# A change to a kernel

A Trainium2 kernel in raw Bass. Each change is traced through the code before it is run; then its result is given, and at the end why.

## The inputs

From the reference program:

~~~python
kernel_name = 'mk_flamingo_gated_d1_seqx_r4_957b65'
~~~

The reference program's inputs, by name, type and shape:

~~~text
x: float32 [4, 512, 512]
ctx_2048: float32 [4, 1601, 512]
g_xattn: float32 [1]
g_ffn: float32 [1]
L0_xattn_q_w: float32 [512, 512]
L0_xattn_q_b: float32 [512]
L0_xattn_k_w: float32 [512, 512]
L0_xattn_k_b: float32 [512]
L0_xattn_v_w: float32 [512, 512]
L0_xattn_v_b: float32 [512]
L0_xattn_k_img_w: float32 [512, 512]
L0_xattn_k_img_b: float32 [512]
L0_xattn_v_img_w: float32 [512, 512]
L0_xattn_v_img_b: float32 [512]
L0_xattn_o_w: float32 [512, 512]
L0_xattn_o_b: float32 [512]
L0_xattn_norm_q_w: float32 [512]
L0_xattn_norm_k_w: float32 [512]
L0_xattn_norm_k_img_w: float32 [512]
L0_ffn_w_gate: float32 [512, 8]
L0_ffn_w_gate_up: float32 [8, 512, 512]
L0_ffn_w_down: float32 [8, 256, 512]
L0_ffn_w_sh_gate_up: float32 [512, 2048]
L0_ffn_w_sh_down: float32 [1024, 512]
~~~

## The kernel

This version passes the check below. Parts that the changes do not touch are left out, as marked.

~~~python
import numpy as np
from contextlib import ExitStack
import concourse.bass as bass
from concourse import mybir
F32 = mybir.dt.float32
F32R = mybir.dt.float32r
U32 = mybir.dt.uint32
ACT = mybir.ActivationFunctionType
ALU = mybir.AluOpType
AX = mybir.AxisListType
NB = 4
D = 512
LQ = 512
NTXT, NIMG = 1344, 257
NK = NTXT + NIMG
NKP = NK + 1
NKT = 13
NCOL = NB * NK
NU = 51
SCALE = 1.0 / float(np.sqrt(np.float32(32.0)))
NE = 8
NG = 4 * NB
NT = 4 * NB
CAP = NB * LQ
NBLK = 2 * CAP // 256 + NE - 1
NCH = 26
# ... lines 27 to 31 left out
def program(nc, ap, ctx):
    pe, dve, act, pool, sp = nc.tensor, nc.vector, nc.scalar, nc.gpsimd, nc.sync
    def sem(name):
        return ctx.enter_context(nc.semaphore(name))
    def sb(stack, name, shape, dt):
        return stack.enter_context(nc.sbuf_tensor(name, shape, dt))
    def mm3(out, ah, al, bh, bl, first, last):
        pe.matmul(out, ah, bh, start=first, stop=False)
        pe.matmul(out, ah, bl, start=False, stop=False)
        return pe.matmul(out, al, bh, start=False, stop=last)
    ps = ctx.enter_context(nc.psum_tensor("ps", [128, 8, 512], F32))
    KHd = nc.dram_tensor("KHd", (D, NCOL), F32).ap()
    KLd = nc.dram_tensor("KLd", (D, NCOL), F32).ap()
    Vd = nc.dram_tensor("Vd", (NCOL, D), F32).ap()
    QHd = nc.dram_tensor("QHd", (NB, D, LQ), F32).ap()
    QLd = nc.dram_tensor("QLd", (NB, D, LQ), F32).ap()
    Xg = nc.dram_tensor("Xg", (NE * CAP, D), F32).ap()
    Yg = nc.dram_tensor("Yg", (256 * NBLK, D), F32).ap()
    ident = sb(ctx, "ident", [128, 128], F32)
    acc = sb(ctx, "acc", [128, NT, D], F32)
# ... lines 52 to 54 left out
    Kst = [sb(ctx, "Kst0", [128, 4, NKP], F32R)]
    Qst = [sb(ctx, "Qst0", [128, 4, LQ], F32R)]
    kflat = Kst[0][:].rearrange("p a b -> p (a b)")
# ... lines 58 to 67 left out
    s_wq, s_wt, s_wi = sem("s_wq"), [sem(f"s_wt{i}") for i in range(2)], [sem(f"s_wi{i}") for i in range(2)]
    s_bq, s_bt, s_bi = sem("s_bq"), sem("s_bt"), sem("s_bi")
    s_ob = sem("s_ob")
    s_ind = sem("s_ind")
    s_ctx = [sem(f"s_ctx{i}") for i in range(3)]
    s_qst = [sem(f"s_qst{i}") for i in range(2)]
    s_st = [sem(f"s_st{i}") for i in range(2)]
    s_v = [sem(f"s_v{i}") for i in range(2)]
    a_wh, d_wl, g_wl = sem("a_wh"), sem("d_wl"), sem("g_wl")
    d_bn = sem("d_bn")
    d_ln, a_lnrt, d_xn = sem("d_ln"), sem("a_lnrt"), sem("d_xn")
    p_mm, d_mm = sem("p_mm"), sem("d_mm")
    p_tr, a_tr, d_tr = sem("p_tr"), sem("a_tr"), sem("d_tr")
# ... lines 81 to 87 stand in the diff
    s_val = [sem(f"s_val{i}") for i in range(2)]
    s_mrow = [sem(f"s_mrow{i}") for i in range(2)]
    s_ind1, s_wo = sem("s_ind1"), sem("s_wo")
# ... lines 91 to 125 left out
    TEXT_AT = (0, NTXT, 2 * NTXT + NB * NIMG, 3 * NTXT + NB * NIMG)
    IMAGE_AT = [2 * NTXT + NIMG * b for b in range(NB)]
    def tile_at(u):
        return 128 * u if u < 30 else 128 * u - 124
    def tile_rows(u):
# ... lines 131 to 144 stand in the diff
    TR4 = 54
    def tr_bank(n):
# ... lines 147 to 149 left out
    def chunk_cols(n):
        u1 = min(2 * n + 1, NU - 1)
# ... lines 152 to 159 stand in the diff
        long = [(c, *x) for c in (0, 1) for x in blocks]
        short = [(c, *x) for c in (2, 3) for x in blocks]
        order = long[:8]
        for i in range(32):
            order.append(short[i])
            if i % 4 != 3:
                order.append(long[8 + i - i // 4])
# ... lines 167 to 169 left out
        return 64 + 65 * G + 4 * sum(x < G for x in (5, 9, 13))
    def head_rows(d, G, c0, c1):
# ... lines 172 to 183 stand in the diff
    aTl = sb(p2, "aTl", [128, 4, LQ], F32R)
    Woh = sb(p2, "Woh", [128, 4, D], F32R)
    Wol = sb(p2, "Wol", [128, 4, D], F32R)
    rt2 = sb(p2, "rt", [128, 2, D], F32)
    ot2 = sb(p2, "ot", [128, 2, D], F32)
    oi = sb(p2, "oi", [128, D], F32)
    si = sb(p2, "si", [128, D], F32)
    p2.close()
    p1r = ExitStack()
    wraw = sb(p1r, "wraw", [128, 2, 2, 2, 4, D], F32)
    sb(p1r, "between", [128, 4, D], F32)
    craw = sb(p1r, "craw", [128, 3, 4, 256], F32)
# ... lines 196 to 203 stand in the diff
    kf = sb(p1, "kf", [128, 3, D], F32)
    vf = sb(p1, "vf", [128, 2, D], F32)
    junk = sb(p1, "junk", [128, D], F32)
    sth = sb(p1, "sth", [128, 2, 4, 256], F32R)
    stl = sb(p1, "stl", [128, 2, 4, 256], F32R)
    lnst = sb(p1, "lnst", [128, NT, 4], F32)
    stq = sb(p1, "stq", [128, 4, 4], F32)
    stk = sb(p1, "stk", [128, 4, 4], F32)
    bst = sb(p1, "bst", [128, 8, 6], F32)
    Wqh, Wql = in_kst0(0, 4, D), in_kst0(2048, 4, D)
    qsh = kflat[:, 4096:5120].rearrange("p (s k n) -> p s k n", s=2, k=4)
    qsl = kflat[:, 5120:6144].rearrange("p (s k n) -> p s k n", s=2, k=4)
# ... lines 216 to 222 stand in the diff
        return W[:, 0 if of_image(u) else 1, kv, part]
    def all_projected(engine):
        engine.wait_ge(p_mm, NMM)
        engine.wait_ge(d_mm, NMM)
        engine.wait_ge(p_tr, NTR)
        engine.wait_ge(a_tr, NTR)
        engine.wait_ge(d_tr, NTR)
        engine.wait_ge(g_cl, NCH)
# ... lines 231 to 246 stand in the diff
    def sp_project():
        xv = ap["x"].rearrange("b (t p) d -> p (b t) d", p=128)
        def load_x(i, k0, k1):
            sp.dma_start(acc[:, k0:k1, :], xv[:, k0:k1, :]).then_inc(s_x[i], 16)
        def load_weight(dst, n, signal):
            sp.dma_start(dst, ap[n].rearrange("(k p) o -> p k o", p=128)).then_inc(signal, 16)
        def load_bias(signal, rows):
            for i, n in rows:
                sp.dma_start(bias[:, i, :], ap[n].partition_broadcast(128)).then_inc(signal, 16)
        def load_chunk(n):
            c0, c1 = chunk_cols(n)
            if n >= 3:
                sp.wait_ge(p_mm, chunk_done(n - 3))
            sp.dma_start(craw[:, n % 3, :, 0:c1 - c0], ap["ctxT"].rearrange("(k p) s -> p k s", p=128)[:, :, c0:c1]).then_inc(s_ctx[n % 3], 16)
        def store_queries(k):
            s, b, c0 = k % 2, k // 4, 128 * (k % 4)
            n = tr_no["q", k]
            sp.wait_ge(a_tr, n + 1)
            sp.wait_ge(d_tr, n + 1)
            for src, dst in ((qsh, QHd), (qsl, QLd)):
                sp.dma_start(dst[b].rearrange("(k p) s -> p k s", p=128)[:, :, c0:c0 + 128], src[:, s].bitcast(F32)).then_inc(s_qst[s], 16)
        def store_keys(n):
            c0, c1 = chunk_cols(n)
            t = tr_no["k", min(2 * n + 1, NU - 1)]
            sp.wait_ge(a_tr, t + 1)
            sp.wait_ge(d_tr, t + 1)
            for src, dst in ((sth, KHd), (stl, KLd)):
                sp.dma_start(dst.rearrange("(k p) s -> p k s", p=128)[:, :, c0:c1], src[:, n % 2, :, 0:c1 - c0].bitcast(F32)).then_inc(s_st[n % 2], 16)
        def store_values(u):
            sp.wait_ge(d_mm, mm_no["v", u] + 1)
            sp.dma_start(Vd[tile_at(u):tile_at(u) + tile_rows(u), :], vf[:tile_rows(u), u % 2, :]).then_inc(s_v[u % 2], 16)
        sp.dma_start(ident[:], ap["ident"]).then_inc(s_const, 16)
        load_x(0, 0, 1)
        sp.dma_start(gin[:, 0:1], ap["g_xattn"].partition_broadcast(128)).then_inc(s_const, 16)
        sp.dma_start(gin[:, 1:2], ap["g_ffn"].partition_broadcast(128)).then_inc(s_const, 16)
        load_weight(qraw, "q_wT", s_wq)
        load_x(1, 1, 4)
# ... lines 284 to 340 stand in the diff
            pe.wait_ge(a_tr, tr_before(n) + 1)
            pe.wait_ge(d_tr, tr_before(n) + 1)
        for g in range(4):
            ins = pe.transpose(ps[:, bank, 128 * g:128 * g + rows], src[:, 128 * g:128 * g + 128], ident[:rows, :rows])
        ins.then_inc(p_tr, 1)
    def pe_max_unit(G, m, r, bank):
        c, j, qt = ORDER_MAX[m]
        c0, c1 = CH[c]
        pe.matmul(ps[:, bank, 0:c1 - c0], Qst[G % 3][0:96, j, 128 * qt:128 * qt + 128], Kst[G % 2][0:96, j, c0:c1],
# ... lines 350 to 354 left out
    def pe_project():
        def x_across(k):
            pe.wait_ge(d_xn, k + 1)
            pe_transposed(xn[:, k % 2, :], 128, tr_no["x", k])
        def project(item, rows, ah, al, wh, wl):
            m = mm_no[item]
            if m >= 4:
                pe.wait_ge(d_mm, m - 3)
            for kk in range(4):
                ins = mm3(ps[:rows, 2 + m % 4, :], ah[:, kk, :], al[:, kk, :], wh[:, kk, :], wl[:, kk, :], kk == 0, kk == 3)
            ins.then_inc(p_mm, 1)
        def project_keys(u, kv):
            n, rows = u // 2, tile_rows(u)
            c0 = 128 * (u % 2)
            if kv == 0 and u % 2 == 0:
# ... lines 370 to 382 stand in the diff
                if ra == 0:
                    pe.wait_ge(s_key[0][0], 48)
                    pe.wait_ge(s_qry[0], 48)
                    pe.wait_ge(a_tr, TR4)
                    pe.wait_ge(d_tr, TR4)
# ... lines 388 to 391 left out
                pe_max_unit(0, ra, ra, ra % 2)
                ra += 1
# ... lines 394 to 406 stand in the diff
            if 0 <= u < NU:
                project_keys(u, 0)
            units(i, 0)
            if 0 <= i - 1 < NT:
                pe.wait_ge(d_qn, i)
                pe_transposed(qf[:, (i - 1) % 2, :], 128, tr_no["q", i - 1])
# ... lines 413 to 424 stand in the diff
    def act_transposed(hi, rows, n):
        act.wait_ge(p_tr, n + 1)
        v = ps[:, tr_bank(n), :].rearrange("p (g s) -> p g s", g=4)[:, :, 0:rows]
        act.activation(hi, v, ACT.Copy).then_inc(a_tr, 1)
    def act_project():
# ... lines 430 to 433 left out
        def weight_high(n, signal, hi, raw):
            act.wait_ge(signal, 16)
            act.activation(hi, raw, ACT.Copy).then_inc(a_wh, 1)
        def chunk_high(n):
            c0, c1 = chunk_cols(n)
            act.wait_ge(s_ctx[n % 3], 16 * (n // 3 + 1))
            if n >= 2:
                act.wait_ge(p_mm, chunk_done(n - 2))
            act.activation(ch[:, n % 2, :, 0:c1 - c0], craw[:, n % 3, :, 0:c1 - c0], ACT.Copy).then_inc(a_ch, 1)
        def x_high(k):
            if k >= 2:
                act.wait_ge(p_mm, mm_no["q", k - 2] + 1)
            act_transposed(xqh[:, k % 2], 128, tr_no["x", k])
# ... lines 447 to 453 stand in the diff
        def k_norm(u):
# ... lines 455 to 461 stand in the diff
        def q_high(k):
            if k >= 2:
                act.wait_ge(s_qst[k % 2], 32 * (k // 2))
            act_transposed(qsh[:, k % 2], 128, tr_no["q", k])
        def k_high(u):
            n, rows, c0 = u // 2, tile_rows(u), 128 * (u % 2)
            if u % 2 == 0 and n >= 2:
                act.wait_ge(s_st[n % 2], 32 * (n // 2))
            act_transposed(sth[:, n % 2, :, c0:c0 + rows], rows, tr_no["k", u])
# ... lines 471 to 482 stand in the diff
                weight_high(1, s_wt[0], W[:, 1, 0, 0], wraw[:, 1, 0, 1])
            if i in (1, 5):
# ... lines 485 to 513 stand in the diff
        dve.tensor_sub(lo, v, hi.bitcast(F32)).then_inc(d_tr, 1)
    def dve_negated(G, ra):
# ... lines 516 to 521 left out
        for k in range(2):
# ... lines 523 to 525 left out
            dve.scalar_tensor_tensor(mn[:, :, 2 * k + 1, :], m, -1.0, mn[:, :, 2 * k, :].bitcast(F32), ALU.mult, ALU.subtract).then_inc(d_mn, 1)
    def dve_max_unit(m, ra, bank):
        c, j, qt = ORDER_MAX[m]
        c0, c1 = CH[c]
        dve.wait_ge(p_ra, ra + 1)
        dve.reduce_max(mp[:, 4 * qt + j, c:c + 1], ps[:, bank, 0:c1 - c0], AX.X).then_inc(d_ra, 1)
# ... lines 532 to 538 left out
    def dve_project():
        def ln_stats(k):
            dve.wait_ge(s_x[(k >= 1) + (k >= 4) + (k >= 8)], 16)
            if k >= 8:
                dve.wait_ge(d_ln, LN_AT[(k - 8 >= 1) + (k - 8 >= 4)] - 2)
            dve.bn_stats(bst[:, k % 8, :], acc[:, k, :]).then_inc(d_bn, 1)
# ... lines 545 to 554 left out
        def centred(k):
            dve.wait_ge(d_ln, LN_AT[(k >= 1) + (k >= 4) + (k >= 8)])
            if k >= 2:
                dve.wait_ge(p_tr, tr_no["x", k - 2] + 1)
            dve.tensor_scalar(xn[:, k % 2, :], acc[:, k, :], lnst[:, k, 0:1], lnst[:, k, 2:3], ALU.subtract, ALU.mult).then_inc(d_xn, 1)
        def x_low(k):
            if k >= 2:
                dve.wait_ge(p_mm, mm_no["q", k - 2] + 1)
            dve_transposed(xql[:, k % 2], xqh[:, k % 2], 128, tr_no["x", k])
        def add_bias(out, item, rows, b):
            m = mm_no[item]
            dve.wait_ge(p_mm, m + 1)
            dve.tensor_tensor(out, ps[:rows, 2 + m % 4, :], bias[:rows, b, :], ALU.add).then_inc(d_mm, 1)
        def q_add(k):
            if k == 0:
                dve.wait_ge(s_bq, 32)
            if k >= 2:
                dve.wait_ge(p_tr, tr_no["q", k - 2] + 1)
            add_bias(qf[:, k % 2, :], ("q", k), 128, QB)
        def k_add(u):
            if u in (0, 21):
                dve.wait_ge(s_bi if u else s_bt, 48)
            if u >= 3:
                dve.wait_ge(p_tr, tr_no["k", u - 3] + 1)
            r = tile_rows(u)
            add_bias(kf[:r, u % 3, :], ("k", u), r, KIB if of_image(u) else KB)
        def v_add(u):
            if u >= 2:
                dve.wait_ge(s_v[u % 2], 16 * (u // 2))
            r = tile_rows(u)
            add_bias(vf[:r, u % 2, :], ("v", u), r, VIB if of_image(u) else VB)
        def q_variance(k):
            dve.wait_ge(a_sqq, k + 1)
            dve.tensor_scalar(stq[:, k % 4, 1:2], stq[:, k % 4, 0:1], 1.0 / D, 1e-6, ALU.mult, ALU.add).then_inc(d_varq, 1)
        def k_variance(u):
            r = tile_rows(u)
            dve.wait_ge(a_sqk, u + 1)
            dve.tensor_scalar(stk[:r, u % 4, 1:2], stk[:r, u % 4, 0:1], 1.0 / D, 1e-6, ALU.mult, ALU.add).then_inc(d_vark, 1)
        def q_scale(k):
# ... lines 594 to 596 left out
            dve.scalar_tensor_tensor(qf[:, k % 2, :], qf[:, k % 2, :], stq[:, k % 4, 3:4], bias[:, QNW, :], ALU.mult, ALU.mult).then_inc(d_qn, 1)
        def k_scale(u):
            r, nw = tile_rows(u), KINW if of_image(u) else KNW
# ... lines 600 to 602 left out
            dve.scalar_tensor_tensor(kf[:r, u % 3, :], kf[:r, u % 3, :], stk[:r, u % 4, 3:4], bias[:r, nw, :], ALU.mult, ALU.mult).then_inc(d_kn, 1)
        def q_low(k):
            if k >= 2:
                dve.wait_ge(s_qst[k % 2], 32 * (k // 2))
            dve_transposed(qsl[:, k % 2], qsh[:, k % 2], 128, tr_no["q", k])
        def k_low(u):
            n, rows, c0 = u // 2, tile_rows(u), 128 * (u % 2)
            if u % 2 == 0 and n >= 2:
# ... lines 611 to 632 stand in the diff
                if i + 3 == 4:
                    ln_finish(2)
                if i + 3 == 8:
                    ln_finish(3)
# ... lines 637 to 644 stand in the diff
                k_add(u)
            if i < NT:
                q_scale(i)
            units(i, 0)
            if 0 <= u < NU:
                k_variance(u)
            if 0 <= i - 1 < NT:
                q_low(i - 1)
            units(i, 1)
# ... lines 654 to 665 stand in the diff
                if k == 0:
                    dve.wait_ge(s_ob, 16)
                    dve.wait_ge(a_tg, 1)
                    dve.wait_ge(d_xn, 16)
# ... lines 670 to 686 stand in the diff
    pe_project()
    act_project()
    dve_project()
    pool_project()
    p1.close()
    guh, gul = [in_kst0(0, 4, 512)], [in_kst0(2048, 4, 512)]
    dnh, dnl = [in_kst0(4096, 2, 512)], [in_kst0(5120, 2, 512)]
    early = Vg[0][:, 0:8, :].rearrange("p a b -> p (a b)").rearrange("p (k n) -> p k n", k=2)
    ON_POOL = (0, 1, 2, 4, 6, 7, 8)
    BANKS_RA = (0, 1, 5)
    NSTEP = NKT * NG + 2
    LASTG = NKT * (NG - 1)
    def unit_plan(first):
        left, plan = 64, []
        for kt in range(NKT):
            q = -(-left // (11 - kt)) if first <= kt < 11 else 0
            left -= q
            places = []
            for n in range(7, 0, -1):
                places.append(-(-q // n))
# ... lines 707 to 713 stand in the diff
        return 14 * G + (kt + 1 if kt < 10 else kt + 2)
    def tot_no(G, kt):
        return 8 * G + {3: 1, 5: 2, 9: 3, 10: 6, 11: 7, 12: 8}[kt]
    def sum_no(G, kt):
# ... lines 718 to 739 stand in the diff
        load_values(1)
        for step in range(NSTEP):
            G, kt = divmod(step, NKT)
            pG = G - 1
            if kt == 12 and G + 1 < NG:
                store_mrow(G + 1)
            if kt == 1 and G >= 1 and pG + 2 < NG:
                sp.wait_ge(p_pv, pv_no(pG, 12))
                load_values(pG + 2)
            for i in range(3):
                if step == LASTG + 2 + 3 * i:
                    if i == 0:
                        sp.wait_ge(p_pv, pv_no(NG - 2, 12))
                        sp.wait_ge(p_sc, exp_no(NG - 2, 12, 3))
# ... lines 754 to 758 left out
            if kt == 5 and G < NG:
                sp.dma_start(Xg[1024 * G:1024 * G + 1024, :], ap["zeros"]).then_inc(s_zero, 16)
            if kt == 10 and G + 2 < NG:
                sp.wait_ge(p_sc, exp_no(G, 9, 3))
                load_keys(G + 2, 0)
            if kt == 12 and G + 2 < NG:
                sp.wait_ge(p_sc, exp_no(G, 12, 3))
                load_keys(G + 2, 1)
                if G + 3 < NG:
                    load_queries(G + 3)
    def pe_heads(bank, w, pt, p0, p1_, first, last):
        for j in range(4):
            ins = pe.matmul(ps[32 * j:32 * j + 32, bank, :], w(j), pt[p0:p1_, j, :], start=first, stop=last, tile_position=(p0, 32 * j))
        return ins
    def pe_project_tile(t, bank):
        for kk in range(4):
            ins = mm3(ps[:, bank, :], aTh[:, kk, 128 * t:128 * t + 128], aTl[:, kk, 128 * t:128 * t + 128],
                      Woh[:, kk, :], Wol[:, kk, :], kk == 0, kk == 3)
# ... lines 777 to 784 stand in the diff
                pe.wait_ge(d_ra, ra - 2)
            return BANKS_RA[(ra - 65) % 3]
# ... lines 787 to 797 left out
        def score(G, kt, j):
            s, m = G % 2, 128 if kt < 12 else 65
            e = exp_no(G, kt, j)
            if kt == 0 and j == 0:
                pe.wait_ge(s_key[s][0], 48 * (G // 2 + 1))
# ... lines 803 to 809 stand in the diff
                pe.wait_ge(s_key[s][1], 144 * (G // 2 + 1))
            if e > 3:
                pe.wait_ge(a_exp, e - 3)
            pe.matmul(ps[:m, 2 + (e - 1) % 3, :], Kst[s][0:100, j, 128 * kt:128 * kt + m], Qst[G % 3][0:100, j, :],
                      start=True, stop=True).then_inc(p_sc, 1)
        def weigh(G, kt, p0, p1_, first, last):
            s = G % 2
            if kt == 0:
# ... lines 818 to 823 stand in the diff
            pe_heads(6, lambda j: Vg[s][p0:p1_, kt, 32 * j:32 * j + 32], P[slot(G, kt)], p0, p1_, first, last).then_inc(p_pv, 1)
        def total(G, kt, p0, p1_, first, last):
# ... lines 826 to 830 left out
            if kt == 10 and first:
                pe.wait_ge(a_txt, 2 * G + 2)
            pe_heads(7, lambda j: ones[p0:p1_, :], P[slot(G, kt)], p0, p1_, first, last).then_inc(p_tot, 1)
        for step in range(NSTEP):
            G, kt = divmod(step, NKT)
            pG, pk = divmod(step - 2, NKT)
            late = step >= 2 and pk in (0, 10)
            more = G + 1 < NG
            plan = PLAN[G][kt] if more else [0] * 7
            at = sum(map(sum, PLAN[G][:kt])) if more else 0
            upto = [at + sum(plan[:i]) for i in range(8)]
            def place(i):
                units(G + 1, upto[i], plan[i])
            def weighing():
                if step >= 2:
                    weigh(pG, pk, 64 if pk == 10 else 0, 65 if pk == 12 else 128, pk in (0, 10), pk == 12)
                    if pk == 9:
                        pe.wait_ge(a_exp, exp_no(pG, 10, 3))
                        pe_heads(6, lambda j: Vg[pG % 2][0:64, 10, 32 * j:32 * j + 32], P[slot(pG, 10)], 0, 64, False, True).then_inc(p_pv, 1)
# ... lines 850 to 909 left out
        for t in range(4):
            pe.wait_ge(a_ath, NG + t)
# ... lines 912 to 918 left out
    def act_attend():
        act.wait_ge(p_mm, NMM)
# ... lines 921 to 932 left out
        def txt_totals(G):
# ... lines 934 to 938 left out
            act.activation(ot2[:, G % 2, :], ps[:, 6, :], ACT.Copy).then_inc(a_txt, 1)
            act.activation(rt2[:, G % 2, :], ps[:, 7, :], ACT.Copy).then_inc(a_txt, 1)
        def img_total(G):
# ... lines 942 to 944 left out
            act.activation(si[:], ps[:, 7, :], ACT.Copy).then_inc(a_si, 1)
        def split(G):
# ... lines 947 to 949 left out
            act.activation(aTh[:, G % 4, :], oi[:], ACT.Copy).then_inc(a_ath, 1)
        for step in range(NSTEP):
# ... lines 952 to 962 left out
            if step == 6:
                act.wait_ge(s_wo, 32)
                for i, src in enumerate((ot2, rt2)):
                    act.activation(Woh[:, 2 * i:2 * i + 2], src[:], ACT.Copy).then_inc(a_woh, 1)
            if kt == 0 and G >= 2 and G - 2 < NG - 1:
                split(G - 2)
            for i in range(3):
                if step == LASTG + 4 + 3 * i:
                    hi = guh[0][:, 2 * i:2 * i + 2] if i < 2 else dnh[0]
                    act.wait_ge(s_gu, 32 * (i + 1))
                    act.activation(hi, early, ACT.Copy).then_inc(a_early, 1)
# ... lines 974 to 976 left out
        for t in range(4):
            cs = slice(128 * t, 128 * t + 128)
            act.wait_ge(d_last, 7 * t + 6)
            act.activation(aTh[:, 3, cs], oi[:, cs], ACT.Copy).then_inc(a_ath, 1)
# ... lines 981 to 995 left out
    def dve_attend():
# ... lines 997 to 1006 left out
        for step in range(NSTEP):
# ... lines 1008 to 1039 left out
            for i in range(3):
                if step == LASTG + 4 + 3 * i:
                    hi, lo = (guh[0][:, 2 * i:2 * i + 2], gul[0][:, 2 * i:2 * i + 2]) if i < 2 else (dnh[0], dnl[0])
                    dve.wait_ge(a_early, i + 1)
                    dve.tensor_tensor(lo, early, hi.bitcast(F32), ALU.subtract).then_inc(d_early, 1)
# ... lines 1045 to 1047 left out
        G = NG - 1
# ... lines 1049 to 1054 left out
        for t in range(4):
# ... lines 1056 to 1065 left out
            dve.wait_ge(a_ath, NG + t)
            dve.tensor_tensor(aTl[:, 3, cs], oi[:, cs], aTh[:, 3, cs].bitcast(F32), ALU.subtract).then_inc(d_last, 1)
# ... lines 1068 to 1072 left out
    def pool_attend():
# ... lines 1074 to 1100 left out
        def split(G):
# ... lines 1102 to 1104 left out
            pool.tensor_tensor(aTl[:, G % 4, :], oi[:], aTh[:, G % 4, :].bitcast(F32), ALU.subtract).then_inc(g_atl, 1)
        for step in range(NSTEP):
# ... lines 1107 to 1111 left out
            if step == 6:
                for i, src in enumerate((ot2, rt2)):
                    k = slice(2 * i, 2 * i + 2)
                    pool.wait_ge(a_woh, i + 1)
                    pool.tensor_tensor(Wol[:, k], src[:], Woh[:, k].bitcast(F32), ALU.subtract).then_inc(g_wol, 1)
# ... lines 1117 to 1146 left out
    both = sb(p3, "both", [128, 4, NE], F32)
# ... lines 1148 to 1174 left out
    dnr.append(sb(p3b, "dnr1", [128, 2, 512], F32))
    xg = [sb(p3b, "xg0", [128, 2, D], F32)]
    sr = sb(p3b, "sr", [128, 2, 256], F32)
    xg.append(sb(p3b, "xg1", [128, 2, D], F32))
# ... lines 1179 to 1183 left out
    yr = sb(p3b, "yr", [128, 2, D], F32)
    hots = sb(p3b, "hots", [128, 2 * NT, NE], F32)
    yposf = sb(p3b, "yposf", [128, 2 * NT], F32)
    gat = sb(p3b, "gat", [128, 4, D], F32)
# ... lines 1188 to 1208 left out
    def dn_used(q):
        if q < 4:
            return p_dn, 8 * q + 8
        if q < TAIL:
            return p_y, 2 * (q - 4) + 2
# ... lines 1214 to 1220 stand in the diff
        return k - 3 if k < 8 else (6 if k == 8 else k - 1)
    def gathered(r):
# ... lines 1223 to 1295 left out
    def pe_ffn():
# ... lines 1297 to 1305 left out
        def gate_or_up(z, f, half):
            tb, q = tb_of(z), set_of(z)
            w, c0, i = q % 2, 256 * half + 128 * f, 2 * f + half
# ... lines 1309 to 1460 left out
    def act_ffn():
        act.wait_ge(d_rs, 8)
        act.wait_ge(g_atl, 15)
        def gu_high(q):
# ... lines 1465 to 1467 left out
            act.activation(guh[q % 2], gur[raw_slot(q)][:], ACT.Copy).then_inc(a_gu, 1)
        def dn_high(q):
# ... lines 1470 to 1472 left out
            act.activation(dnh[q % 2], dnr[raw_slot(q)][:], ACT.Copy).then_inc(a_dn, 1)
        def across(k):
            act.wait_ge(p_xt, k + 1)
            v = ps[:, across_bank(k), :].rearrange("p (g s) -> p g s", g=4)
            act.activation(xTh[k // 4][:, :, 128 * (k % 4):128 * (k % 4) + 128], v, ACT.Copy).then_inc(a_xt, 1)
        def products(z, f):
# ... lines 1479 to 1486 left out
            act.activation(ah[s][:, f, :], af[:, f, :], ACT.Copy).then_inc(a_ah, 1)
        def rows_high(j):
# ... lines 1489 to 1491 left out
            act.activation(xh[:, j % 2], ps[:, j % 2, :].rearrange("p (g s) -> p g s", g=4), ACT.Copy).then_inc(a_xh, 1)
# ... lines 1493 to 1497 left out
        def product_high(j):
# ... lines 1499 to 1501 left out
            act.activation(th[:, j % 2], ps[:, 6 + j % 2, 0:256].rearrange("p (g s) -> p g s", g=2), ACT.Copy).then_inc(a_th, 1)
# ... lines 1503 to 1505 left out
        act.activation(gth[:], gtr[:], ACT.Copy).then_inc(a_gt, 1)
# ... lines 1507 to 1543 left out
    def dve_ffn():
        dve.wait_ge(d_rs, 8)
        dve.wait_ge(g_atl, 15)
        def normed(k):
            if k >= 8:
                dve.wait_ge(s_scat[(k - 8) // 4], 128)
            dve.tensor_scalar(xn3[:, k % 8, :], acc[:, k, :], st3[:, k, 6:7], st3[:, k, 10:11], ALU.subtract, ALU.mult).then_inc(d_xn3, 1)
# ... lines 1551 to 1609 left out
        def place(tb):
            k0 = 4 * tb
            dve.wait_ge(p_pf, tb + 1)
            dve.tensor_tensor(rank[:], ps[:, 7, 64:96].rearrange("p (k e) -> p k e", k=4),
                              wide(EBASE.unsqueeze(1), [128, 4, NE]), ALU.add).then_inc(d_pos, 1)
            dve.wait_ge(d_pos, 4 * tb + 1)
            dve.tensor_tensor(hot[:], hot[:], wide(rank[:].unsqueeze(2), [128, 4, 2, NE]), ALU.mult).then_inc(d_pos, 1)
            dve.wait_ge(d_pos, 4 * tb + 2)
            dve.tensor_reduce(posf[:, k0:k0 + 4, :], hot[:], axis=AX.X, op=ALU.add).then_inc(d_pos, 1)
            dve.wait_ge(d_pos, 4 * tb + 3)
            dve.tensor_copy(pos[:, k0:k0 + 4, :], posf[:, k0:k0 + 4, :]).then_inc(d_pos, 1)
        def table():
            count, blocks, first = tab[:, 0, 0:NE], tab[:, 1, 0:NE], tab[:, 2, 0:NE]
            after, base, inner = tab[:, 3, :], tab[:, 4, :], tab[:, 5, :]
            w8 = tabw[:, 0:NE, :]
            dve.wait_ge(p_pf, 4)
            dve.tensor_copy(count, ps[:, 7, 128:136]).then_inc(d_tab, 1)
            dve.wait_ge(d_tab, 1)
            dve.tensor_tensor(w8, wide(count.unsqueeze(2), [128, NE, NE]), wide(STEPS.unsqueeze(1), [128, NE, NE]), ALU.is_gt).then_inc(d_tab, 1)
            dve.wait_ge(d_tab, 2)
            dve.tensor_reduce(blocks, w8, axis=AX.X, op=ALU.add).then_inc(d_tab, 1)
            dve.wait_ge(d_tab, 3)
            dve.tensor_tensor(w8, wide(blocks.unsqueeze(1), [128, NE, NE]), BELOW, ALU.mult).then_inc(d_tab, 1)
            dve.wait_ge(d_tab, 4)
            dve.tensor_reduce(first, w8, axis=AX.X, op=ALU.add).then_inc(d_tab, 1)
            dve.wait_ge(d_tab, 5)
            dve.tensor_tensor(tabw[:], wide(BLOCK.unsqueeze(2), [128, NBLK, NE]), wide(first.unsqueeze(1), [128, NBLK, NE]), ALU.is_ge).then_inc(d_tab, 1)
            dve.wait_ge(d_tab, 6)
            dve.tensor_reduce(after, tabw[:], axis=AX.X, op=ALU.add).then_inc(d_tab, 1)
            dve.wait_ge(d_tab, 7)
            dve.tensor_tensor(tabw[:], tabw[:], wide(first.unsqueeze(1), [128, NBLK, NE]), ALU.mult).then_inc(d_tab, 1)
            dve.wait_ge(d_tab, 8)
            dve.tensor_reduce(base, tabw[:], axis=AX.X, op=ALU.max).then_inc(d_tab, 1)
            dve.wait_ge(d_tab, 9)
            dve.tensor_tensor(inner, BLOCK, base, ALU.subtract).then_inc(d_tab, 1)
            dve.tensor_scalar(row_e[:], after[0:1], -1.0, None, ALU.add).then_inc(d_tab, 1)
            dve.wait_ge(d_tab, 10)
            dve.tensor_scalar(inner, inner, 7.0, -8.0, ALU.min, ALU.add).then_inc(d_tab, 1)
            dve.wait_ge(d_tab, 12)
            dve.scalar_tensor_tensor(row_r[:], after[0:1], 8.0, inner[0:1], ALU.mult, ALU.add).then_inc(d_tab, 1)
            dve.scalar_tensor_tensor(shift[:], first, 256.0, EBASE, ALU.mult, ALU.subtract).then_inc(d_tab, 1)
# ... lines 1651 to 1708 left out
        for z in range(8):
# ... lines 1710 to 1712 left out
            for f in range(2):
                for half in range(2):
                    i = 2 * f + half
                    if z in ROUTE_STEP and i < 2:
                        tb = ROUTE_STEP.index(z)
                        if i == 0:
                            route(tb)
                    for k in ACROSS.get((z, i), ()):
                        across(k)
# ... lines 1722 to 1735 stand in the diff
                rows_low(j + 1)
            rows_product(j)
# ... lines 1738 to 1757 left out
    def pool_ffn():
        pool.wait_ge(d_rs, 8)
        def gu_low(q):
            pool.wait_ge(a_gu, q)
            pool.tensor_tensor(gul[q % 2], gur[raw_slot(q)][:], guh[q % 2].bitcast(F32), ALU.subtract).then_inc(g_gu, 1)
        def dn_low(q):
            pool.wait_ge(a_dn, q)
            pool.tensor_tensor(dnl[q % 2], dnr[raw_slot(q)][:], dnh[q % 2].bitcast(F32), ALU.subtract).then_inc(g_dn, 1)
        def scatter(tb):
            if tb == 0:
                pool.wait_ge(s_zero, 16 * NG)
# ... lines 1769 to 1813 left out
def kernel(**inputs):
# ... lines 1815 to 1820 left out
    ind = np.zeros((4, NKP), np.float32)
# ... lines 1822 to 1852 left out
~~~

## The check

Each version is built for the chip and then run in the instruction-level simulator with its race detector on. The run must end, and the outputs must be finite and agree with the reference within bounds. A version can fail by a data race, a semaphore race, a deadlock, NaN or inf, wrong values, a read of memory that it has not written, or a refusal by the build. The simulator fills memory that was never written with NaN and refuses most reads of bytes that still belong to an earlier tile.

## Change 1, to the kernel above

~~~diff
--- before.py
+++ after.py
@@ -81,7 +81,7 @@
     a_sqq, d_varq, a_rtq, d_rcq, d_qn = sem("a_sqq"), sem("d_varq"), sem("a_rtq"), sem("d_rcq"), sem("d_qn")
     a_sqk, d_vark, a_rtk, d_rck, d_kn = sem("a_sqk"), sem("d_vark"), sem("a_rtk"), sem("d_rck"), sem("d_kn")
     a_ch, g_cl = sem("a_ch"), sem("g_cl")
-    a_ind = sem("a_ind")
+    g_ind = sem("g_ind")
     d_ob = sem("d_ob")
     s_key = [[sem(f"s_key{i}{j}") for j in range(2)] for i in range(2)]
     s_qry = [sem(f"s_qry{i}") for i in range(3)]
@@ -131,14 +131,15 @@
         return 4 if u == 29 else 128
     def of_image(u):
         return 21 <= u < 30
-    NIT = NU + 2
+    LAG = 3
+    NIT = NU + LAG + 1
     MM, TR = [], [("x", 0)]
     for i in range(NIT):
         MM += [("q", i)] if i < NT else []
-        MM += [("k", i - 1), ("v", i - 1)] if 0 <= i - 1 < NU else []
+        MM += [("k", i - LAG), ("v", i - LAG)] if 0 <= i - LAG < NU else []
         TR += [("x", i + 1)] if i + 1 < NT else []
         TR += [("q", i - 1)] if 0 <= i - 1 < NT else []
-        TR += [("k", i - 2)] if 0 <= i - 2 < NU else []
+        TR += [("k", i - LAG - 1)] if 0 <= i - LAG - 1 < NU else []
     NMM, NTR = len(MM), len(TR)
     mm_no = {x: n for n, x in enumerate(MM)}
     tr_no = {x: n for n, x in enumerate(TR)}
@@ -152,8 +153,8 @@
         return tile_at(2 * n), tile_at(u1) + tile_rows(u1)
     def chunk_done(n):
         return mm_no["v", min(2 * n + 1, NU - 1)] + 1
-    def units_behind(i):
-        return min(64, 3 * max(0, i - 26))
+    def units_behind(u):
+        return min(64, 3 * max(0, u - 25))
     CH = [(0, 512), (512, 1024), (1024, NTXT), (NTXT, NKP)]
     def max_order():
         blocks = [(j, qt) for j in range(4) for qt in range(4)]
@@ -172,12 +173,12 @@
         return d[128 * (G % 4):128 * (G % 4) + 128, c0:c1].rearrange("(j p) s -> p j s", p=32)
     p2 = ExitStack()
     Kst.append(sb(p2, "Kst1", [128, 4, NKP], F32R))
-    Vg1 = sb(p2, "Vg1", [128, NKT, 128], F32)
+    Vg = [sb(p2, "Vg0", [128, NKT, 128], F32)]
     ones = sb(p2, "ones", [128, 32], F32)
     P = [sb(p2, f"P{i}", [128, 4, LQ], F32) for i in range(4)]
     fill = sb(p2, "fill", [128, 88], F32)
     Qst.append(sb(p2, "Qst1", [128, 4, LQ], F32R))
-    Vg = [sb(p2, "Vg0", [128, NKT, 128], F32), Vg1]
+    Vg.append(sb(p2, "Vg1", [128, NKT, 128], F32))
     Qst.append(sb(p2, "Qst2", [128, 4, LQ], F32R))
     sacc = sb(p2, "sacc", [128, 4, LQ], F32)
     aTh = sb(p2, "aTh", [128, 4, LQ], F32R)
@@ -196,8 +197,8 @@
     p1r.close()
     p1 = ExitStack()
     W = sb(p1, "W", [128, 2, 2, 2, 4, D], F32R)
-    xn = sb(p1, "xn", [128, 2, D], F32)
-    qf = sb(p1, "qf", [128, 2, D], F32)
+    xq = sb(p1, "xq", [128, 4, D], F32)
+    xn, qf = xq[:, 0:2], xq[:, 2:4]
     cl = sb(p1, "cl", [128, 3, 4, 256], F32R)
     bias = sb(p1, "bias", [128, 8, D], F32)
     ch = sb(p1, "ch", [128, 2, 4, 256], F32R)
@@ -216,7 +217,7 @@
     qxflat = Qst[0][:].rearrange("p a b -> p (a b)")
     xqh = qxflat[:, 0:1024].rearrange("p (s k n) -> p s k n", s=2, k=4)
     xql = qxflat[:, 1024:2048].rearrange("p (s k n) -> p s k n", s=2, k=4)
-    xflat = xn[96:100].rearrange("p a b -> p (a b)")
+    indf = xq[96:100].rearrange("p a b -> p (a b)")[:, 0:NKP]
     obb = bias[:, QB, :]
     qraw = wraw[:, 0, 0, 1]
     def w_of(u, kv, part):
@@ -231,16 +232,26 @@
         for i in range(2):
             engine.wait_ge(s_st[i], 32 * (NCH // 2))
             engine.wait_ge(s_v[i], 16 * ((NU + 1 - i) // 2))
-    def load_keys(G, part):
+    def load_keys(G, part, rows=(0, 1, 2)):
         s, t0, i0 = G % 2, TEXT_AT[G // 4], IMAGE_AT[G // 4]
         pieces = [(0, 1280, t0)] if part == 0 else [(1280, NTXT, t0 + 1280), (NTXT, NK, i0), (NK, NKP, i0 + NIMG - 1)]
-        for p0, d in ((0, KHd), (32, KHd), (64, KLd)):
+        for r in rows:
+            p0, d = 32 * r, (KHd, KHd, KLd)[r]
             for c0, c1, at in pieces:
                 sp.dma_start(Kst[s][p0:p0 + 32, :, c0:c1].bitcast(F32), head_rows(d, G, at, at + c1 - c0),
                              allow_slow_non_contiguous=c1 - c0 == 1).then_inc(s_key[s][part], 16)
     def load_queries(G):
         for p0, d in ((0, QHd), (32, QLd), (64, QHd)):
             sp.dma_start(Qst[G % 3][p0:p0 + 32].bitcast(F32), head_rows(d[G // 4], G, 0, LQ)).then_inc(s_qry[G % 3], 16)
+    def load_values(G):
+        b, g, s = G // 4, G % 4, G % 2
+        rows = slice(128 * g, 128 * g + 128)
+        t0, i0 = TEXT_AT[b], IMAGE_AT[b]
+        sp.dma_start(Vg[s][:, 0:10, :], Vd[t0:t0 + 1280, rows].rearrange("(t p) d -> p t d", p=128)).then_inc(s_val[s], 16)
+        sp.dma_start(Vg[s][0:64, 10, :], Vd[t0 + 1280:t0 + NTXT, rows]).then_inc(s_val[s], 16)
+        sp.dma_start(Vg[s][64:128, 10, :], Vd[i0:i0 + 64, rows]).then_inc(s_val[s], 16)
+        sp.dma_start(Vg[s][:, 11, :], Vd[i0 + 64:i0 + 192, rows]).then_inc(s_val[s], 16)
+        sp.dma_start(Vg[s][0:65, 12, :], Vd[i0 + 192:i0 + NIMG, rows]).then_inc(s_val[s], 16)
     def store_mrow(G):
         sp.wait_ge(d_ra, rows_ra(G) + 1)
         sp.dma_start(Qst[G % 3][96:100].bitcast(F32), mrow[:].bitcast(F32)).then_inc(s_mrow[G % 2], 16)
@@ -284,57 +295,59 @@
         load_chunk(0)
         load_weight(wraw[:, 1, 0, 1], "k_wT", s_wt[0])
         load_bias(s_bq, ((QB, "q_b"), (QNW, "norm_q_w")))
+        load_x(2, 4, 8)
         load_weight(wraw[:, 1, 1, 1], "v_wT", s_wt[1])
         load_bias(s_bt, ((KB, "k_b"), (KNW, "norm_k_w"), (VB, "v_b")))
-        load_x(2, 4, 8)
         load_chunk(1)
         load_x(3, 8, 16)
         load_chunk(2)
-        sp.wait_ge(a_wh, 1)
-        sp.wait_ge(d_wl, 1)
+        sp.wait_ge(a_wh, 2)
+        sp.wait_ge(d_wl, 2)
         load_weight(qraw, "k_img_wT", s_wi[0])
         load_weight(wraw[:, 0, 1, 1], "v_img_wT", s_wi[1])
         load_bias(s_bi, ((KIB, "k_img_b"), (KINW, "norm_k_img_w"), (VIB, "v_img_b")))
         for i in range(NIT):
-            if i % 2 and (i + 3) // 2 in range(3, NCH):
-                load_chunk((i + 3) // 2)
+            u = i - LAG
+            if u >= 0 and u % 2 == 0 and 3 <= u // 2 + 2 < NCH:
+                load_chunk(u // 2 + 2)
             if 0 <= i - 1 < NT:
                 store_queries(i - 1)
             if i == 17:
                 sp.wait_ge(d_qn, 16)
                 sp.dma_start(obb, ap["o_b"].partition_broadcast(128)).then_inc(s_ob, 16)
-            if 18 <= i < 22:
-                c = i - 18
-                c0, c1 = 400 * c, 400 * c + 400 if c < 3 else NKP
-                if c == 0:
-                    sp.wait_ge(p_tr, tr_no["x", 15] + 1)
-                else:
-                    sp.wait_ge(a_ind, 4 * c)
-                sp.dma_start(xflat[:, 0:c1 - c0], ap["ind"][:, c0:c1]).then_inc(s_ind, 16)
-            if i == 19:
+                sp.wait_ge(p_tr, tr_no["q", 15] + 1)
+                sp.dma_start(indf, ap["ind"]).then_inc(s_ind, 16)
+            if i == 18:
                 for j in range(2):
                     sp.wait_ge(s_qst[j], 256)
                     sp.wait_ge(s_st[j], 32 * 3)
-                load_keys(0, 0)
+            if 19 <= i < 22:
+                load_keys(0, 0, (i - 19,))
+            if i == 22:
                 load_queries(0)
-            if i == 27:
+            if u == 25:
                 for j in range(2):
                     sp.wait_ge(s_st[j], 32 * 6)
                 load_keys(0, 1)
-            if i == 31:
-                sp.wait_ge(a_ind, 16)
+            if u == 31:
+                sp.wait_ge(g_ind, 4)
                 sp.wait_ge(p_mm, mm_no["v", 29] + 1)
                 sp.dma_start(Kst[1][96:100].bitcast(F32), Kst[0][96:100].bitcast(F32)).then_inc(s_ind1, 16)
                 load_queries(1)
-                load_keys(1, 0)
+            if 32 <= u < 35:
+                load_keys(1, 0, (u - 32,))
+            if u == 35:
                 load_keys(1, 1)
-            if 0 <= i - 1 < NU:
-                store_values(i - 1)
-            if i == 51:
+            if u == 36:
+                for j in range(2):
+                    sp.wait_ge(s_v[j], 16 * 15)
+                load_values(0)
+            if u == 50:
                 store_mrow(0)
-            u = i - 2
-            if 0 <= u < NU and (u % 2 or u == NU - 1):
-                store_keys(u // 2)
+            if 0 <= u < NU:
+                store_values(u)
+            if 0 <= u - 1 < NU and (u % 2 == 0 or u == NU):
+                store_keys((u - 1) // 2)
     def pe_transposed(src, rows, n):
         bank = tr_bank(n)
         if tr_before(n) >= 0:
@@ -370,13 +383,13 @@
                 pe.wait_ge(a_ch, n + 1)
                 pe.wait_ge(g_cl, n + 1)
             if u in (0, 21):
-                pe.wait_ge(a_wh, (2 if u == 0 else 4) + kv)
+                pe.wait_ge(a_wh, (3 if u == 0 else 5) + kv)
                 pe.wait_ge(g_wl, (1 if u == 0 else 3) + kv)
             project(("kv"[kv], u), rows, ch[:, n % 2, :, c0:c0 + rows], cl[:, n % 3, :, c0:c0 + rows], w_of(u, kv, 0), w_of(u, kv, 1))
         ra = 0
         def units(i, part):
             nonlocal ra
-            first, last = units_behind(i - 1), units_behind(i)
+            first, last = units_behind(i - LAG - 1), units_behind(i - LAG)
             for r in range(first, last):
                 if (r - first) != part:
                     continue
@@ -394,13 +407,13 @@
         pe.wait_ge(s_const, 48)
         x_across(0)
         for i in range(NIT):
-            u = i - 1
+            u = i - LAG
             if i + 1 < NT:
                 x_across(i + 1)
             if i < NT:
                 if i == 0:
-                    pe.wait_ge(a_wh, 1)
-                    pe.wait_ge(d_wl, 1)
+                    pe.wait_ge(a_wh, 2)
+                    pe.wait_ge(d_wl, 2)
                 pe.wait_ge(a_tr, tr_no["x", i] + 1)
                 pe.wait_ge(d_tr, tr_no["x", i] + 1)
                 project(("q", i), 128, xqh[:, i % 2], xql[:, i % 2], Wqh, Wql)
@@ -413,12 +426,12 @@
             if 0 <= u < NU:
                 project_keys(u, 1)
             units(i, 1)
-            if 0 <= i - 2 < NU:
-                pe.wait_ge(d_kn, i - 1)
-                r = tile_rows(i - 2)
-                pe_transposed(kf[:r, (i - 2) % 3, :], r, tr_no["k", i - 2])
+            if 0 <= u - 1 < NU:
+                pe.wait_ge(d_kn, u)
+                r = tile_rows(u - 1)
+                pe_transposed(kf[:r, (u - 1) % 3, :], r, tr_no["k", u - 1])
             units(i, 2)
-            if i == 50:
+            if u == 49:
                 pe.wait_ge(d_mn, 4)
                 pe.wait_ge(d_ra, 63)
                 pe_mrow(0)
@@ -447,7 +460,7 @@
         def q_norm(k):
             act.wait_ge(d_mm, mm_no["q", k] + 1)
             act.wait_ge(a_sqq, k)
-            act.wait_ge(a_sqk, max(0, min(k - 1, NU)))
+            act.wait_ge(a_sqk, max(0, k - LAG))
             act.activation(junk[:], qf[:, k % 2, :], ACT.Square, accum_out=stq[:, k % 4, 0:1]).then_inc(a_sqq, 1)
             act.wait_ge(d_varq, k + 1)
             act.activation(stq[:, k % 4, 2:3], stq[:, k % 4, 1:2], ACT.Sqrt).then_inc(a_rtq, 1)
@@ -455,7 +468,7 @@
             rows = tile_rows(u)
             act.wait_ge(d_mm, mm_no["k", u] + 1)
             act.wait_ge(a_sqk, u)
-            act.wait_ge(a_sqq, min(u + 2, NT))
+            act.wait_ge(a_sqq, min(u + LAG + 1, NT))
             act.activation(junk[:rows], kf[:rows, u % 3, :], ACT.Square, accum_out=stk[:rows, u % 4, 0:1]).then_inc(a_sqk, 1)
             act.wait_ge(d_vark, u + 1)
             act.activation(stk[:rows, u % 4, 2:3], stk[:rows, u % 4, 1:2], ACT.Sqrt).then_inc(a_rtk, 1)
@@ -471,12 +484,13 @@
         ln_root(0)
         act.wait_ge(s_const, 48)
         act.activation(tg[:], gin[:], ACT.Tanh).then_inc(a_tg, 1)
-        weight_high(0, s_wq, Wqh, qraw)
+        for h in (slice(0, 2), slice(2, 4)):
+            weight_high(0, s_wq, Wqh[:, h], qraw[:, h])
         x_high(0)
         ln_root(1)
         chunk_high(0)
         for i in range(NIT):
-            u = i - 1
+            u = i - LAG
             if i + 1 < NT:
                 x_high(i + 1)
             if i == 0:
@@ -485,29 +499,20 @@
                 ln_root(2 if i == 1 else 3)
             if i < NT:
                 q_norm(i)
-            if i == 0:
+            if i == 1:
                 weight_high(2, s_wt[1], W[:, 1, 1, 0], wraw[:, 1, 1, 1])
+            if i == 2:
                 chunk_high(1)
             if i in (6, 8):
                 weight_high(3, s_wi[i // 2 - 3], W[:, 0, i // 2 - 3, 0], wraw[:, 0, i // 2 - 3, 1])
-            if i % 2 and 2 <= (i + 1) // 2 < NCH:
-                chunk_high((i + 1) // 2)
+            if u >= 0 and u % 2 == 0 and 2 <= u // 2 + 1 < NCH:
+                chunk_high(u // 2 + 1)
             if 0 <= u < NU:
                 k_norm(u)
             if 0 <= i - 1 < NT:
                 q_high(i - 1)
-            if 0 <= i - 2 < NU:
-                k_high(i - 2)
-            if 18 <= i < 22:
-                c = i - 18
-                c0, c1 = 400 * c, 400 * c + 400 if c < 3 else NKP
-                act.wait_ge(s_ind, 16 * (c + 1))
-                if c == 0:
-                    act.wait_ge(p_mm, mm_no["q", 15] + 1)
-                    for j in range(2):
-                        act.wait_ge(s_qst[j], 256)
-                for j in range(4):
-                    act.activation(Kst[0][96:100, j, c0:c1], xflat[:, 0:c1 - c0], ACT.Copy).then_inc(a_ind, 1)
+            if 0 <= u - 1 < NU:
+                k_high(u - 1)
     def dve_transposed(lo, hi, rows, n):
         dve.wait_ge(a_tr, n + 1)
         v = ps[:, tr_bank(n), :].rearrange("p (g s) -> p g s", g=4)[:, :, 0:rows]
@@ -611,22 +616,23 @@
                 dve.wait_ge(s_st[n % 2], 32 * (n // 2))
             dve_transposed(stl[:, n % 2, :, c0:c0 + rows], sth[:, n % 2, :, c0:c0 + rows], rows, tr_no["k", u])
         def units(i, part):
-            first, last = units_behind(i - 1), units_behind(i)
+            first, last = units_behind(i - LAG - 1), units_behind(i - LAG)
             if first + part < last:
                 dve_max_unit(first + part, first + part, (first + part) % 2)
         ln_stats(0)
         ln_finish(0)
         centred(0)
+        for n, h in enumerate((slice(0, 2), slice(2, 4))):
+            dve.wait_ge(a_wh, n + 1)
+            dve.tensor_tensor(Wql[:, h], qraw[:, h], Wqh[:, h].bitcast(F32), ALU.subtract).then_inc(d_wl, 1)
+        x_low(0)
         for k in (1, 2, 3):
             ln_stats(k)
-        dve.wait_ge(a_wh, 1)
-        dve.tensor_tensor(Wql, qraw, Wqh.bitcast(F32), ALU.subtract).then_inc(d_wl, 1)
-        x_low(0)
         ln_finish(1)
         centred(1)
         centred(2)
         for i in range(NIT):
-            u = i - 1
+            u = i - LAG
             if i + 1 < NT:
                 x_low(i + 1)
             if i + 3 < NT:
@@ -637,8 +643,6 @@
                 centred(i + 3)
             if i < NT:
                 q_add(i)
-            for k in {0: (4, 5, 6, 7), 1: (8, 9), 2: (10, 11), 3: (12, 13), 4: (14, 15)}.get(i, ()):
-                ln_stats(k)
             if i < NT:
                 q_variance(i)
             if 0 <= u < NU:
@@ -654,12 +658,14 @@
             if 0 <= u < NU:
                 k_scale(u)
                 v_add(u)
-            if 0 <= i - 2 < NU:
-                k_low(i - 2)
+            if 0 <= u - 1 < NU:
+                k_low(u - 1)
             units(i, 2)
-            if i == 49:
+            for k in {0: (4, 5, 6, 7), 1: (8, 9), 2: (10, 11), 3: (12, 13), 4: (14, 15)}.get(i, ()):
+                ln_stats(k)
+            if u == 48:
                 dve_negated(0, 64)
-            if i == 50:
+            if u == 49:
                 dve_mrow(0, 0)
             if 18 <= i < 34:
                 k = i - 18
@@ -670,17 +676,27 @@
                 dve.scalar_tensor_tensor(acc[:, k, :], obb, tg[:, 0:1], acc[:, k, :], ALU.mult, ALU.add).then_inc(d_ob, 1)
     def pool_project():
         def weight_low(n, lo, raw, hi):
-            pool.wait_ge(a_wh, n + 1)
+            pool.wait_ge(a_wh, n + 2)
             pool.tensor_tensor(lo, raw, hi.bitcast(F32), ALU.subtract).then_inc(g_wl, 1)
         def chunk_low(n):
             c0, c1 = chunk_cols(n)
             pool.wait_ge(a_ch, n + 1)
+            if 10 <= n < 14:
+                pool.wait_ge(g_ind, n - 9)
             pool.tensor_tensor(cl[:, n % 3, :, 0:c1 - c0], craw[:, n % 3, :, 0:c1 - c0], ch[:, n % 2, :, 0:c1 - c0].bitcast(F32), ALU.subtract).then_inc(g_cl, 1)
         chunk_low(0)
         for kv in range(2):
             weight_low(1 + kv, W[:, 1, kv, 1], wraw[:, 1, kv, 1], W[:, 1, kv, 0])
         for n in range(1, NCH):
             chunk_low(n)
+            if n == 9:
+                pool.wait_ge(s_ind, 16)
+                pool.wait_ge(p_mm, mm_no["q", 15] + 1)
+                for j in range(2):
+                    pool.wait_ge(s_qst[j], 256)
+            if 9 <= n < 13:
+                pool.wait_ge(g_cl, n + 1)
+                pool.tensor_copy(Kst[0][96:100, n - 9, :], indf).then_inc(g_ind, 1)
             if n in (3, 4):
                 weight_low(n, W[:, 0, n - 3, 1], wraw[:, 0, n - 3, 1], W[:, 0, n - 3, 0])
     sp_project()
@@ -707,7 +723,7 @@
                 q -= places[-1]
             plan.append(places)
         return plan
-    PLAN = [unit_plan(3)] + [unit_plan(0)] * NG
+    PLAN = [unit_plan(0)] * (NG + 1)
     def exp_no(G, kt, j):
         return 52 * G + 4 * kt + j + 1
     def pv_no(G, kt):
@@ -718,22 +734,12 @@
         return 6 * G + max(1, ON_POOL.index(kt))
     def slot(G, kt):
         return (NKT * G + kt) % 4
-    def load_values(G):
-        b, g, s = G // 4, G % 4, G % 2
-        rows = slice(128 * g, 128 * g + 128)
-        t0, i0 = TEXT_AT[b], IMAGE_AT[b]
-        sp.dma_start(Vg[s][:, 0:10, :], Vd[t0:t0 + 1280, rows].rearrange("(t p) d -> p t d", p=128)).then_inc(s_val[s], 16)
-        sp.dma_start(Vg[s][0:64, 10, :], Vd[t0 + 1280:t0 + NTXT, rows]).then_inc(s_val[s], 16)
-        sp.dma_start(Vg[s][64:128, 10, :], Vd[i0:i0 + 64, rows]).then_inc(s_val[s], 16)
-        sp.dma_start(Vg[s][:, 11, :], Vd[i0 + 64:i0 + 192, rows]).then_inc(s_val[s], 16)
-        sp.dma_start(Vg[s][0:65, 12, :], Vd[i0 + 192:i0 + NIMG, rows]).then_inc(s_val[s], 16)
     def first_weights(k, q):
         if k == 4:
             return ap["w_sh_down"][0:256, :].rearrange("(k p) h -> p k h", p=128)[:, :, 256 * q:256 * q + 256]
         return ap["w_sh_gate_up"].rearrange("(k p) f -> p k f", p=128)[:, k:k + 2, 1024 * q:1024 * q + 256]
     def sp_attend():
         all_projected(sp)
-        load_values(0)
         for i, dst in enumerate((ot2, rt2)):
             sp.dma_start(dst[:], ap["o_wT"].rearrange("(k p) o -> p k o", p=128)[:, 2 * i:2 * i + 2, :]).then_inc(s_wo, 16)
         load_queries(2)
@@ -777,8 +783,6 @@
         ins.then_inc(p_ra, 1)
     def pe_attend():
         pe.wait_ge(d_mm, NMM)
-        pe.wait_ge(a_tr, NTR)
-        pe.wait_ge(d_tr, NTR)
         ra = 65
         def ra_bank():
             if ra >= 68:
@@ -803,7 +807,7 @@
                 pe.wait_ge(s_qry[G % 3], 48 * (G // 3 + 1))
                 pe.wait_ge(s_mrow[s], 16 * (G // 2 + 1))
                 if G == 0:
-                    pe.wait_ge(a_ind, 16)
+                    pe.wait_ge(g_ind, 4)
                 if G == 1:
                     pe.wait_ge(s_ind1, 16)
             if kt == 10 and j == 0:
@@ -818,6 +822,9 @@
                 pe.wait_ge(s_val[s], 80 * (G // 2 + 1))
                 if G:
                     pe.wait_ge(d_oi, G)
+                else:
+                    pe.wait_ge(a_tr, NTR)
+                    pe.wait_ge(d_tr, NTR)
             if kt == 10 and first:
                 pe.wait_ge(a_txt, 2 * G + 1)
             pe.wait_ge(a_exp, exp_no(G, kt, 3))
@@ -1214,7 +1221,7 @@
         return p_dn, 32 + 8 * (q - TAIL) + 8
     ACROSS = {(0, 0): (4,), (0, 1): (5, 6), (0, 2): (7,), (2, 0): (8,), (2, 1): (9,), (2, 2): (10,), (2, 3): (11,),
               (3, 0): (12,), (3, 1): (13,), (3, 2): (14,), (3, 3): (15,)}
-    ROUTE_STEP = (0, 1, 3, 4)
+    ROUTE_STEP = (0, 1, 4, 5)
     def across_bank(k):
         return (6, 4, 5)[k % 3] if k < 8 else 6
     def across_before(k):
@@ -1722,14 +1729,14 @@
                 products(z, f)
                 if f == 0 and z in ROUTE_STEP:
                     choose(ROUTE_STEP.index(z))
-            if z in ROUTE_STEP:
-                place(ROUTE_STEP.index(z))
-                if z == 4:
-                    table()
             if z == 7:
                 rows_low(0)
             if z:
                 down(z - 1)
+            if z in ROUTE_STEP:
+                place(ROUTE_STEP.index(z))
+                if z == 5:
+                    table()
         down(7)
         for j in range(NTILE):
             if j + 1 < NTILE:
~~~

### Trace

1. Hunks in order.
- `a_ind` becomes `g_ind`.
- `LAG = 3`, `NIT = 55`; MM and TR lists rebuilt; `units_behind` takes u.
- Vg0 and Vg1 swap places in p2.
- xn and qf become halves of `xq`; `indf` spans 1602 columns of `xq[96:100]`.
- `load_keys` gains `rows`; `load_values` moves up.
- SP: load order, `a_wh`/`d_wl` values, key pieces, early `load_values(0)`.
- PE, ACT, DVE: u = i - LAG; Wq split in halves; `ln_stats` moved.
- Pool: indicator copies into Kst0, `a_wh` offset +2.
- `PLAN[0]` starts at kt 0; the `a_tr`/`d_tr` waits move from the start of `pe_attend` into `weigh`.
- `ROUTE_STEP` becomes (0,1,4,5); `place` and `table` follow `down(z - 1)`.

2. Numbering. PE at trip i issues x(i+1), q(i), k(u), transpose q(i-1), v(u), transpose k(u-1). MM appends q(i), k(i-3), v(i-3); TR appends x(i+1), q(i-1), k(i-4). At i=0 only x1 and q0 appear; at i=20, k17, v17, transpose k16; at i=54, u=51, only transpose k50. The lists match the issue order.

3. Is `TR4 = 54` still reachable when unit 0 waits `a_tr, TR4`? Units start at u=26, i=29. By then 16 x, 16 q and k0..k24 have been transposed: 57. Index 54 is k22, as before, and its consumers need nothing from the units. The wait for 54 can be met. Units end with 64 at u=47, then `u == 48` negates and `u == 49` makes mrow: consistent.

4. Weight counts. ACT increments `a_wh`: Wq halves 1,2; k at i=0 is 3; v at i=1 is 4; image weights 5 and 6. PE waits 3+kv at u=0 and 5+kv at u=21; Pool waits n+2 = 3,4,5,6. DVE makes `d_wl` 2 after both halves; PE waits for 2. SP waits for both at 2 before reloading `qraw`. All agree.

5. Start-up cycle? DVE runs `centred(0)`, low halves, `x_low(0)`, then stats 1..3. ACT runs Wq high, `x_high(0)`, then `ln_root(1)`. `x_low(0)` needs `x_high(0)`, which needs only x0 transposed, which `centred(0)` permits. Stats 4..7 come at the end of i=0, ahead of `ln_finish(2)` at i=1; 8..15 end at i=4, ahead of `ln_finish(3)` at i=5. Stats 12 waits for `LN_AT[2] - 2`, and finish 2 precedes it. The inner lines of `ln_finish` are left out, but the order of its inputs holds.

6. Chunks. SP loads n at u=2(n-2), ACT splits at u=2(n-1), PE uses it at u=2n. Chunk 3 loads at u=2 after `chunk_done(0)` = v1; chunk 25 loads at u=46 and is split at u=48. Chunks 0..2 are loaded before the loop. ACT splits chunk 1 at i=2, and PE first needs it at u=2, i=5. No cycle.

7. ACT accumulators: at trip i the earlier k norms number i-3, so `max(0, k - LAG)` fits; `k_norm(u)` waits `u + LAG + 1`, already reached by `q_norm(i)`. Both hold.

8. Who still uses xq when the indicators land? `indf` covers xn wholly, qf slot 0 and 66 columns of slot 1. SP waits `d_qn` 16 and the transpose of q15, the last PE read; x15 was transposed earlier on the in-order PE. The source is [4, 1602], and so is the destination.

9. Pool copies into `Kst[0][96:100, n - 9, :]`. These bytes held Wqh, Wql, qsh and qsl. Pool waits for `s_ind` 16, `mm_no["q", 15] + 1`, and both `s_qst` at 256; the stores had themselves waited for `a_tr` and `d_tr` of q15. Four copies follow n=9..12, giving `g_ind` 4. Source and destination are SBUF, which GpSimd may access. The Trainium skill's GPSIMD page warns that consecutive Pool instructions are no barrier between cores; partitions 96..99 belong to one core, and `g_cl`/`g_ind` waits stand between neighbours besides.

10. Can Pool stall PE for ever there? Chunk 10 is needed at u=20, i=23. SP issues query store 15 at i=16 and the indicators at i=17, after loading chunk 9. Those need nothing from chunk 10. The stall ends.

11. Key loads. At i=18 SP waits `s_st` 96. Store 6 (i=17) may be in flight: can it fill the count for store 4? `k_high` and `k_low` for chunk 6 wait `s_st[0]` 96 first, and store 6 waits for them. Stores 0..5 are therefore complete and cover columns 0..1279. Rows at i=19,20,21 give 48 on `s_key[0][0]`. Part 1 at u=25 needs chunks through 11, stored at u=24. Units needing it come later.

12. Vg0. Kst1 takes 4*1602*4 = 25632 bytes; Vg0 takes 6656, ending at 32288. It overlays W[:,0], 32768 bytes of image weights, last read by v29. SP waited `mm_no["v", 29] + 1` at u=31, before `load_values(0)` at u=36. W[:,1] starts at 32768, so later text projections are untouched.

13. Are the DRAM values ready? `s_v` at 240 each covers tiles 0..29; `v_add(30)` waits the same 240 before store 30, so no later store can substitute. Batch 0 reads rows 0..1343 (tiles 0..10) and 2688..2944 (tiles 21..23). Five DMAs give `s_val[0]` 80, the first wait value.

14. Qst1 begins at 32288+128+32768+352 = 65536, exactly xq. `load_queries(1)` at u=31 writes partitions 0..95 after q15 left and after `g_ind` 4. Vg1, over cl, is loaded only after `all_projected(sp)`.

15. Removed PE waits. Scores use banks 2..4 and new units 0, 1, 5. Projection banks 2..5 are released by `d_mm, NMM`. DVE's mrow read at u=49 precedes `v_add(50)`, whose increment completes NMM, and VectorE is strict FIFO. The old units in banks 0 and 1 are earlier still. Do the last transposes occupy these banks? `tr_bank` is left out, but units alternate 0 and 1 and projections take 2..5 while transposes continue, leaving 6 and 7. Bank 6 gets the moved waits in the first `weigh`; the first PE total, for kt 3, is later than `weigh(0, 0)` on PE. Closed for the printed lines.

16. `unit_plan(0)` for G=0 places at most 6 per step from kt 0. Kst1 and Qst1 were requested before the attention phase; the unit waits (787..797) are left out. Other G values already use this plan.

17. Routing. Tokens 8..11 go across at z=2 and 12..15 at z=3; their routes move to z=4 and 5. `place(0)` still precedes `choose(1)`, protecting `hot`; `table` follows `place(3)` at z=5, before the loop over z ends at 7. `down(z - 1)` concerns the previous step. PE and Pool counterparts are left out; no printed line makes `down` depend on `place`.

18. No fault is established. The riskiest new access is the early Vg0 load over W, closed by `sp.wait_ge(p_mm, mm_no["v", 29] + 1)`; next is PE's earlier start, closed by `d_mm, NMM` and the waits in `weigh`. The remaining doubt is unprinted routing code. Forecast: it passes.

Verdict before the run: it passes the check (chance of passing: 83 in 100).

### Result

The version passed the check. It also gave the right result on a Trainium2 chip.

## Why change 1 passed

A near version failed with a data race:

~~~text
RaceCondition: Serialization hazard (Pool instruction with Q7 core 6 reading SBUF partitions 96-111 then Pool instruction with Q7 core 0 reading SBUF partitions 96-111): the earlier instruction is Pool instruction #19 and engine Pool is only synchronized with Pool instructions through #17 when the current instruction issues; two Q7 cores both reading, or both writing, the same 16 SBUF partitions at the same time can corrupt data and hang the Pool engine (seen on trn2 hardware). Make the Pool engine wait for the earlier instruction's completion before it issues the current one.
Earlier instruction:
[cut]
~~~

From that version to this one:

~~~diff
--- before.py
+++ after.py
@@ -682,4 +682,6 @@
             c0, c1 = chunk_cols(n)
             pool.wait_ge(a_ch, n + 1)
+            if 10 <= n < 14:
+                pool.wait_ge(g_ind, n - 9)
             pool.tensor_tensor(cl[:, n % 3, :, 0:c1 - c0], craw[:, n % 3, :, 0:c1 - c0], ch[:, n % 2, :, 0:c1 - c0].bitcast(F32), ALU.subtract).then_inc(g_cl, 1)
         chunk_low(0)
@@ -694,4 +696,5 @@
                     pool.wait_ge(s_qst[j], 256)
             if 9 <= n < 13:
+                pool.wait_ge(g_cl, n + 1)
                 pool.tensor_copy(Kst[0][96:100, n - 9, :], indf).then_inc(g_ind, 1)
             if n in (3, 4):
~~~

The easiest place to break is the indicator copy that the change moves to Pool: `pool.tensor_copy(Kst[0][96:100, n - 9, :], indf)`. Its operands start at partition 96, so Q7 core 0 serves partitions 96-99. The neighbouring `chunk_low` subtractions span all 128 partitions, where core 6 serves 96-111. Two different cores can then be on the same 16 partitions at once.

The near version lacked two waits. Its message names core 6 reading 96-111 in an earlier Pool instruction, then core 0 reading 96-111, with Pool synchronised only through #17 while the earlier one is #19. That is a chunk subtraction followed by a copy, likely `chunk_low(9)` and the first copy. In this version `pool.wait_ge(g_cl, n + 1)` makes each copy wait for the subtraction before it.

The reverse order, core 0 and then core 6, is closed by `pool.wait_ge(g_ind, n - 9)` for n = 10..13: chunk 10 waits for 1, chunk 13 for 4. That direction alone was not run.

The deciding rule, that two Q7 cores both reading or both writing the same 16 partitions need a completion wait between them, comes from the message. The GPSIMD page states only the related stale-read warning and the wait that cures it.

The trace in hindsight. The forecast was right. Step 9 decided it, by "`g_cl`/`g_ind` waits stand between neighbours besides".

Step 9 is false in "partitions 96..99 belong to one core": core 0 serves them in the copy and core 6 in the 128-partition subtraction. The waits it treated as extra are what the pass rests on.

Step 5 holds for the order it claims: `ln_stats` 4..7 stand at the end of trip 0 and `ln_finish(2)` falls at i=1 (i + 3 == 4). The inner lines of `ln_finish` are left out, as the step says.

Step 15 inferred banks 6 and 7 from the left-out `tr_bank`; steps 16 and 17 also rested on left-out lines. The pass settles these doubts for the simulator, and the chip run gave the right result.

To carry over. When a Pool instruction on operands that start at a partition other than 0 is placed between full-height Pool instructions, map the Q7 cores from each operand's start and check for a completion wait on both sides.
